# A change to a kernel

A Trainium2 kernel in raw Bass. Each change is traced through the code before it is run; then its result is given, and at the end why.

## The inputs

The reference program's inputs, by name, type and shape:

~~~text
x: float32 [2, 512, 1024]
ctx_4096: float32 [2, 1024, 1024]
g_xattn: float32 [1]
g_ffn: float32 [1]
L0_xattn_x1_scale: float32 [1]
L0_xattn_x1_zp: float32 [1]
L0_xattn_x2_scale: float32 [1]
L0_xattn_x2_zp: float32 [1]
L0_ffn_router_w: float32 [1024, 16]
L0_ffn_router_b: float32 [16]
L0_ffn_router_bias: float32 [16]
L0_ffn_ew1: float32 [16, 1024, 256]
L0_ffn_eb1: float32 [16, 256]
L0_ffn_ew2: float32 [16, 1024, 256]
L0_ffn_eb2: float32 [16, 256]
L0_ffn_ew3: float32 [16, 256, 1024]
L0_ffn_eb3: float32 [16, 1024]
L0_ffn_sw1: float32 [1024, 512]
L0_ffn_sb1: float32 [512]
L0_ffn_sw2: float32 [1024, 512]
L0_ffn_sb2: float32 [512]
L0_ffn_sw3: float32 [512, 1024]
L0_ffn_sb3: float32 [1024]
~~~

## The kernel

This version passes the check below. Parts that the changes do not touch are left out, as marked.

~~~python
import concourse.bass as bass
from concourse import mybir
from contextlib import ExitStack
F32, F16, I32, I16 = mybir.dt.float32, mybir.dt.float16, mybir.dt.int32, mybir.dt.int16
ALU = mybir.AluOpType
ACT = mybir.ActivationFunctionType
AX = mybir.AxisListType.X
P = 128
B, S, D = 2, 512, 1024
KC = D // P
NT = B * S // P
TB = NT // B
E, INTER = 16, 256
GROUPS = 4
SI = 2 * INTER
SC = SI // P
HC = INTER // P
TOPK = 2
SLOTS = TOPK
XLINKS = 3 + NT
QMAX = 255.0
HALF = 128.0
XS = 16.0
WS = 16.0
HS = 0.25
UPS = XS * WS
# ... lines 27 to 29 left out
def build(nc, x, ctx_in, g_xattn, g_ffn, x1_scale, x1_zp, x2_scale, x2_zp, router_w, router_b, router_bias,
# ... lines 31 to 35 left out
    with es:
        def sb(name, shape, dt):
            return es.enter_context(nc.sbuf_tensor(name, shape, dt))
        sems = {}
        def sem(name):
            sems[name] = es.enter_context(nc.semaphore(name))
            return sems[name]
        X = sb("X", [P, NT, D], F32)
# ... lines 44 to 46 left out
        rows = sb("rows", [P, 2, D], F32)
        areaQ = sb("areaQ", [P, 3072], F32)
        wrow = sb("wrow", [P, 2, 2 * D], F16)
        areaW = sb("areaW", [P, 8192], F32)
        SW3 = sb("SW3", [P, 2, SC, D], F16)
# ... lines 52 to 58 left out
        XT = view(areaT, 0, 8192, F16, "p (h k t) -> p h k t", h=2, k=KC)
        Q2 = view(area2, 0, 4096, F16, "p (k n) -> p k n", k=KC)
        Q1T = view(areaQ, 0, 2048, F16, "p (j k t) -> p j k t", j=TB, k=KC)
        QB = view(areaQ, 2048, 1024, F16, "p (a n) -> p a n", a=2)
        CTX0 = view(areaT, 0, 8192, F32, "p (k n) -> p k n", k=KC)
        SW = view(areaW, 0, 8192, F16, "p (h c k n) -> p h c k n", h=2, c=2 * SC, k=KC)
        HT = view(areaH, 0, 2048, F16, "p (h c t) -> p h c t", h=2, c=SC)
        W12F = ring[:, :, :].rearrange("p a n -> p (a n)").rearrange("p (k n) -> p k n", k=KC)
        W3F = [ring[:, 2 * j:2 * j + 2, :] for j in range(SLOTS)]
        W12S = [view(a, 0, 4096, F16, "p (h k n) -> p h k n", h=2, k=KC) for a in (area2, areaW)]
        W3S = [view(areaW, 4096 + 2048 * j, 2048, F16, "p (h c n) -> p h c n", h=2, c=HC) for j in range(SLOTS)]
        W3X = view(areaW, 0, 2048, F16, "p (h c n) -> p h c n", h=2, c=HC)
        HX = view(areaW, 2048, 2048, F16, "p (h c t) -> p h c t", h=2, c=HC)
# ... lines 72 to 81 stand in the diff
        RW = sb("RW", [P, KC, 2, E], F16)
        rb = sb("rb", [P, 2, E], F32)
        sbT = sb("sbT", [P, 2, SC], F32)
        sc6 = sb("sc6", [P, 8], F32)
        sc1 = sb("sc1", [6, 1], F32)
        scx = sb("scx", [6, P], F32)
        cf = sb("cf", [P, 16], F32)
        stats = sb("stats", [P, NT, 12], F32)
        mv = sb("mv", [P, NT, 2], F32)
        lnA = sb("lnA", [P, NT], F32)
        lnB = sb("lnB", [P, NT], F32)
# ... lines 93 to 97 left out
        idh = sb("idh", [P, P], F16)
        onesh = sb("onesh", [P, P], F16)
# ... lines 100 to 108 left out
        PS = es.enter_context(nc.psum_tensor("PS", [P, 8, 512], F32))
        def bank16(b):
            return PS[:, b, :].bitcast(F16).rearrange("p (k t) -> p k t", k=KC)
# ... lines 112 to 127 left out
        seen = small(E // 2, dt=F16)
        m16 = small(E)
        CE, spread = lg, t1
        sA = small(8 + E)
        sB = small(8 + E)
        GR = view(areaQ, 1024, 2048, F32, "p (j b t) -> p j b t", j=SLOTS, b=B)
# ... lines 134 to 139 stand in the diff
        DN_BANK = (6, 0, 2, 4, 6, 0, 2, 4)
        WROW = [wrow[:, i % 2, :] for i in range(NT)]
        for q in range(2):
            WROW[2 + q] = SW3[:, 0, 2 * q:2 * q + 2, :].rearrange("p a n -> p (a n)")
            WROW[TB + 2 + q] = ring[:, q, :].bitcast(F16)
        x_in = [sem(f"x_in{i}") for i in range(NT)]
        ring_in = [sem(f"ring_in{i}") for i in range(4)]
        c0_in = [sem(f"c0_in{i}") for i in range(KC)]
        small_in, bias_in = sem("small_in"), sem("bias_in")
        sc_wide, sc_T, sc_rdy = sem("sc_wide"), sem("sc_T"), sem("sc_rdy")
        consts, ident_rdy, v_chain = sem("consts"), sem("ident_rdy"), sem("v_chain")
# ... lines 151 to 158 stand in the diff
        r1_done = sem("r1_done")
        at_done, at_read = sem("at_done"), sem("at_read")
        ln_xs, ln_hi, ln_lo = sem("ln_xs"), sem("ln_hi"), sem("ln_lo")
        tk_T, tk_hi, tk_lo = sem("tk_T"), sem("tk_hi"), sem("tk_lo")
        rw_hi, rw_lo = sem("rw_hi"), sem("rw_lo")
        su_done, su_silu, su_hf, su_hi, su_lo = sem("su_done"), sem("su_silu"), sem("su_hf"), sem("su_hi"), sem("su_lo")
        sd_done, sd_read = sem("sd_done"), sem("sd_read")
        lg_done, lg_read, lg_sub, lg_exp = sem("lg_done"), sem("lg_read"), sem("lg_sub"), sem("lg_exp")
        m_rdy, cnt_done, el_rdy = sem("m_rdy"), sem("cnt_done"), sem("el_rdy")
        gate_rdy, gate_T, gateT_rdy, gd_out, g_in = sem("gate_rdy"), sem("gate_T"), sem("gateT_rdy"), sem("gd_out"), sem("g_in")
        s3_in, b3_in, eb_in = sem("s3_in"), sem("b3_in"), [sem("eb_in0"), sem("eb_in1")]
        w12_in, w12_hi, w12_lo = [sem(f"w12_in{q}") for q in range(4)], sem("w12_hi"), sem("w12_lo")
        w3_in, w3_hi, w3_lo = [sem("w3_in0"), sem("w3_in1")], sem("w3_hi"), sem("w3_lo")
        eu_done, eu_silu, eu_gated = sem("eu_done"), sem("eu_silu"), sem("eu_gated")
        eu_hf, eu_hi, eu_lo = sem("eu_hf"), sem("eu_hi"), sem("eu_lo")
        dn_done, y_rdy, y_out, rows_fin = sem("dn_done"), sem("y_rdy"), sem("y_out"), sem("rows_fin")
        further, x_chain = sem("further"), sem("x_chain")
        xw_in, xw_hi, xw_lo = [sem(f"xw_in{q}") for q in range(4)], sem("xw_hi"), sem("xw_lo")
        xw3_in, xw3_hi, xw3_lo = sem("xw3_in"), sem("xw3_hi"), sem("xw3_lo")
        xb_in, xg_rdy, xg_T, xgT_rdy = sem("xb_in"), sem("xg_rdy"), sem("xg_T"), sem("xgT_rdy")
        xgd_out, xg_in = sem("xgd_out"), sem("xg_in")
        xu_done, xu_silu, xu_gated = sem("xu_done"), sem("xu_silu"), sem("xu_gated")
        xu_hf, xu_hi, xu_lo = sem("xu_hf"), sem("xu_hi"), sem("xu_lo")
        xd_done, xd_read = sem("xd_done"), sem("xd_read")
        block = es.enter_context(nc.Block())
        CHUNKS = ([("sw", 0, c) for c in range(2 * SC)] + [("ctx", 1, k) for k in range(KC)]
# ... lines 185 to 191 left out
        def consumed(r):
            kind, b, k = CHUNKS[r]
            if kind == "ctx":
                return c_int, b * KC + k + 1
            if kind == "sw":
                return lo_done(k)
            return sw_lo, SW3_LO + k + 1
        def chosen(eng):
            eng.wait_ge(el_rdy, 1)
# ... lines 201 to 210 stand in the diff
                    sp.wait_ge(*consumed(r - 4))
                if kind == "sw":
                    w = sw1 if k % 2 == 0 else sw2
                    sp.dma_start(ring[:, r % 4, :].rearrange("p (k n) -> p k n", k=KC),
                                 w.rearrange("(k p) n -> p k n", p=P)[:, :, (k // 2) * P:(k // 2 + 1) * P])\
                        .then_inc(ring_in[r % 4], 16)
                    return
                rs = slice(k * P, (k + 1) * P)
                src = ctx_in[b, rs, :] if kind == "ctx" else sw3[rs, :]
# ... lines 220 to 227 stand in the diff
            sp.dma_start(rb[:, 1, :], router_bias.partition_broadcast(P)).then_inc(bias_in, 16)
            sp.dma_start(RW32[:, :, :], router_w.rearrange("(k p) e -> p k e", p=P)).then_inc(bias_in, 16)
            def turn_q1(i):
                sp.wait_ge(x_q, i + 1)
                if i == TB:
                    sp.wait_ge(at_done, TB)
                sp.dma_start_transpose(Q1T[:, i % TB, :, :], QB[:, i % 2, :]).then_inc(q1t_in[i % 2], 16)
            def turn_tokens(i):
                sp.wait_ge(ln_hi, i + 1)
                sp.wait_ge(ln_lo, i + 1)
# ... lines 238 to 315 left out
            for i in range(NT):
                if i < NT - 1:
                    sp.wait_ge(y_rdy, 2 * i + 2)
                    sp.dma_start(out_rows[i * P:(i + 1) * P, :], X[:, i, :]).then_inc(y_out, 16)
                    continue
                for h in range(2):
                    hs = slice(h * 512, (h + 1) * 512)
                    sp.wait_ge(y_rdy, 2 * i + h + 1)
                    sp.dma_start(out_rows[i * P:(i + 1) * P, hs], X[:, i, hs]).then_inc(y_out, 16)
            sp.wait_ge(y_out, 16 * (NT + 1))
        @block.gpsimd
        def _(pool):
            nc.gpsimd.memset(idf[:, :], 0.0).then_inc(consts, 1)
            pool.wait_ge(consts, 1)
            nc.gpsimd.affine_select(out=idf[:, :], in_=idf[:, :], compare_op=ALU.not_equal, fill=1.0, base=0,
                                    pattern=[[-1, P]], channel_multiplier=1).then_inc(ident_rdy, 1)
            nc.gpsimd.memset(idh[:, :], 0.0).then_inc(consts, 1)
            nc.gpsimd.memset(mhalf[:, :], -0.5).then_inc(consts, 1)
            nc.gpsimd.memset(onesh[:, :], 1.0).then_inc(consts, 1)
            pool.wait_ge(consts, 4)
            nc.gpsimd.affine_select(out=idh[:, :], in_=idh[:, :], compare_op=ALU.not_equal, fill=1.0, base=0,
                                    pattern=[[-1, P]], channel_multiplier=1).then_inc(ident_rdy, 1)
            nc.gpsimd.iota(iota[:, :], pattern=[[1, 32]], base=0, channel_multiplier=0,
                           allow_small_or_imprecise_dtypes=True).then_inc(consts, 1)
            nc.gpsimd.iota(desc[:, :], pattern=[[-1, E]], base=E, channel_multiplier=0,
                           allow_small_or_imprecise_dtypes=True).then_inc(consts, 1)
            def rstd(lo, n, tiles):
                pool.wait_ge(mv_rdy, tiles)
                nc.gpsimd.tensor_tensor(lnR[:, lo:lo + n], lnV[:, lo:lo + n], mhalf[:, 0:n], ALU.pow)\
# ... lines 345 to 356 stand in the diff
                pool.wait_ge(g_in, 16)
                pool.wait_ge(eu_silu, u + 1)
                nc.gpsimd.tensor_tensor(SA[:, u % 2, :], SA[:, u % 2, :], GR[:, j, b, :], ALU.mult).then_inc(eu_gated, 1)
            for u in range(8):
# ... lines 361 to 371 left out
        def _(act):
            scalars = (x1_scale, x1_zp, x2_scale, x2_zp, g_xattn, g_ffn)
            for n in range(len(scalars)):
                act.dma_start(sc1[n:n + 1, 0:1], scalars[n].rearrange("(a n) -> a n", a=1)).then_inc(small_in, 16)
            act.wait_ge(consts, 4)
            nc.scalar.activation(cf[:, 13:14], mhalf[:, 0:1], ACT.Silu)
# ... lines 378 to 384 stand in the diff
                                     scale=lnA[:, i:i + 1]).then_inc(x_int, 1)
            def quant_ctx(b, k):
                n = b * KC + k
                if b:
                    arrived(act, RING_AT["ctx", b, k])
                    src = ring[:, RING_AT["ctx", b, k] % 4, :]
                else:
                    act.wait_ge(c0_in[k], 16)
                    src = CTX0[:, k, :]
                if n >= 2:
                    act.wait_ge(q2_rdy, n - 1)
                nc.scalar.activation(QI[:, n % 2, :], src, ACT.Relu, bias=cf[:, 12:13],
                                     scale=cf[:, 2:3]).then_inc(c_int, 1)
            def hi_chunk(kind, k):
                r = RING_AT[kind, 0, k]
                arrived(act, r)
                if kind == "sw":
                    dst = SW[:, 0, k, :, :].rearrange("p k n -> p (k n)")
                else:
                    dst = SW3[:, 0, k, :]
# ... lines 405 to 423 stand in the diff
            def tk_lo_evac(i):
                act.wait_ge(tk_T, 2 * i + 2)
                nc.scalar.activation(XT[:, 1, :, i * P:(i + 1) * P], bank16(1), ACT.Copy).then_inc(tk_lo, 1)
            def su_silu_of(u):
# ... lines 428 to 430 left out
                nc.scalar.activation(SA[:, u % 2, :], PS[:, SU_BANK[u], :], ACT.Silu,
                                     bias=sbT[:, 0, u % SC:u % SC + 1], scale=1.0 / UPS).then_inc(su_silu, 1)
            def su_hi_of(u):
                act.wait_ge(su_hf, u + 1)
                if u == SC:
                    act.wait_ge(sd_done, TB)
                nc.scalar.activation(HT[:, 0, u % SC, :], SA[:, u % 2, :], ACT.Copy, scale=HS / UPS).then_inc(su_hi, 1)
            def small_work():
# ... lines 439 to 455 stand in the diff
                ln_rows(i)
                tk_hi_evac(i)
                tk_lo_evac(i)
                if i >= 2:
                    hi_chunk("sw", i + 2)
            for c in range(6, 8):
                hi_chunk("sw", c)
# ... lines 463 to 471 left out
            for k in range(4):
                quant_ctx(1, k)
            su_silu_of(2)
            quant_ctx(1, 4)
            quant_ctx(1, 5)
            su_hi_of(2)
# ... lines 478 to 483 stand in the diff
            su_hi_of(3)
            hi_chunk("sw3", 2)
            hi_chunk("sw3", 3)
# ... lines 487 to 490 left out
            def split_up_quarter(signal, count, got, j, q):
                act.wait_ge(signal, count)
                ks = slice(2 * q, 2 * q + 2)
                nc.scalar.activation(W12S[j][:, 0, ks, :], W12F[:, ks, :], ACT.Copy, scale=WS).then_inc(got, 1)
            def eu_silu_of(u):
# ... lines 496 to 503 left out
                nc.scalar.activation(SA[:, u % 2, :], PS[:, EU_BANK[u], :], ACT.Silu, bias=ebc[:, j, 0, u % 2:u % 2 + 1],
                                     scale=1.0 / UPS).then_inc(eu_silu, 1)
            def eu_hi_of(u):
                j, b, c = u // 4, u // 2 % 2, u % 2
                act.wait_ge(eu_hf, u + 1)
                nc.scalar.activation(HE[b][:, 0, j * HC + c, :], SA[:, u % 2, :], ACT.Copy, scale=HS / UPS)\
# ... lines 510 to 531 left out
            with act.If(n > SLOTS):
                act.wait_ge(eu_done, 8)
                with act.Fori(SLOTS, n) as a:
# ... lines 535 to 540 left out
                    for u in range(4):
                        act.wait_ge(xu_done, 4 * a - 8 + u + 1)
                        nc.scalar.activation(SA[:, u % 2, :], PS[:, 4 + 2 * (u % 2), :], ACT.Silu,
                                             bias=ebc[:, SLOTS, 0, u % 2:u % 2 + 1], scale=1.0 / UPS).then_inc(xu_silu, 1)
                        act.wait_ge(xu_hf, 4 * a - 8 + u + 1)
                        nc.scalar.activation(HX[:, 0, u % 2, u // 2 * S:(u // 2 + 1) * S], SA[:, u % 2, :], ACT.Copy,
                                             scale=HS / UPS).then_inc(xu_hi, 1)
# ... lines 548 to 553 left out
        def _(dve):
            chain = [0]
            def link(ins):
                chain[0] += 1
                ins.then_inc(v_chain, 1)
                dve.wait_ge(v_chain, chain[0])
            v = nc.vector
            norms = [0]
            def bn(i):
                for h in range(2):
                    ins = v.bn_stats(stats[:, i, 6 * h:6 * h + 6], X[:, i, h * 512:(h + 1) * 512])
                link(ins)
                link(v.bn_aggr(mv[:, i, :], stats[:, i, :]))
                v.tensor_scalar(lnV[:, i:i + 1], mv[:, i, 1:2], EPS, None, ALU.add).then_inc(mv_rdy, 1)
            def coefs(lo, n, scale_ap, scale, off_ap):
                sl = slice(lo, lo + n)
                norms[0] += 1
                dve.wait_ge(rstd_rdy, norms[0])
                link(v.tensor_scalar(lnA[:, sl], lnR[:, sl], scale_ap if scale_ap is not None else scale, None, ALU.mult))
                ins = v.scalar_tensor_tensor(lnB[:, sl], mv[:, sl, 0], -1.0, lnA[:, sl], ALU.mult, ALU.mult)
                if off_ap is None:
                    ins.then_inc(coef2, 1)
                    return
                link(ins)
                v.tensor_scalar(lnB[:, sl], lnB[:, sl], off_ap, None, ALU.add).then_inc(coef1, 1)
            def clamp_x(i):
                dve.wait_ge(x_int, i + 1)
                if i >= 2:
                    dve.wait_ge(q1_T, min(i - 1, TB))
                if i >= TB + 2:
                    dve.wait_ge(q1t_in[i % 2], 16)
                v.tensor_scalar(QB[:, i % 2, :], QI[:, 2 + i % 2, :], QMAX, -HALF, ALU.min, ALU.add).then_inc(x_q, 1)
            def evac_q1(i):
                dve.wait_ge(q1_T, i + 1)
                v.tensor_copy(Q1T[:, i, :, :], bank16(2 + i % 2)).then_inc(q1_rdy, 1)
            def clamp_ctx(b, k):
                dve.wait_ge(c_int, b * KC + k + 1)
# ... lines 591 to 597 stand in the diff
                if k == KC - 1:
                    ins.then_inc(s2_rdy, 1)
                else:
                    link(ins)
            def lo_chunk(kind, k):
                r = RING_AT[kind, 0, k]
                dve.wait_ge(sw_hi, (k if kind == "sw" else 2 * SC + k) + 1)
                if kind == "sw":
                    lo, hi = (SW[:, h, k, :, :].rearrange("p k n -> p (k n)") for h in (1, 0))
                else:
                    lo, hi = SW3[:, 1, k, :], SW3[:, 0, k, :]
                v.scalar_tensor_tensor(lo, ring[:, r % 4, :], WS, hi, ALU.mult, ALU.subtract).then_inc(sw_lo, 1)
            def row_terms(b):
                dve.wait_ge(r1_done, b + 1)
                v.tensor_scalar(r1[:, b * TB:(b + 1) * TB], PS[:, 3, 0:TB], cf[:, 7:8], cf[:, 6:7], ALU.mult, ALU.add)\
                    .then_inc(r1_rdy, 1)
            def shared_biases():
# ... lines 615 to 622 stand in the diff
                    .then_inc(at_read, 1)
                dve.wait_ge(at_read, i + 1)
            def ln2_lo(i):
                dve.wait_ge(ln_xs, i + 1)
                dve.wait_ge(ln_hi, i + 1)
                v.tensor_tensor(WROW[i][:, D:2 * D], rows[:, i % 2, :], WROW[i][:, 0:D], ALU.subtract)\
                    .then_inc(ln_lo, 1)
            def su_gate(u):
                dve.wait_ge(su_silu, u + 1)
                v.scalar_tensor_tensor(SA[:, u % 2, :], PS[:, SU_BANK[u] + 1, :], sbT[:, 1, u % SC:u % SC + 1],
                                       SA[:, u % 2, :], ALU.add, ALU.mult).then_inc(su_hf, 1)
            def su_low(u):
                dve.wait_ge(su_hi, u + 1)
                v.scalar_tensor_tensor(HT[:, 1, u % SC, :], SA[:, u % 2, :], HS / UPS, HT[:, 0, u % SC, :], ALU.mult,
                                       ALU.subtract).then_inc(su_lo, 1)
# ... lines 638 to 640 left out
            def sd_evac(i):
                dve.wait_ge(sd_done, i + 1)
                pb = SD_BANK[i]
                Xi = X[:, i, :].rearrange("p (h n) -> p h n", h=2)
                v.scalar_tensor_tensor(Xi, PS[:, pb:pb + 2, :], cf[:, 11:12], Xi, ALU.mult, ALU.add)\
# ... lines 646 to 721 left out
            def low_down(j):
                for q in range(HC):
                    dve.wait_ge(w3_hi, HC * j + q + 1)
                    v.scalar_tensor_tensor(W3S[j][:, 1, q, :], W3F[j][:, q, :], WS, W3S[j][:, 0, q, :], ALU.mult,
                                           ALU.subtract).then_inc(w3_lo, 1)
            def eu_gate(u):
                j = u // 4
                dve.wait_ge(eu_gated, u + 1)
                v.scalar_tensor_tensor(SA[:, u % 2, :], PS[:, EU_BANK[u] + 1, :], ebu[:, j, u % 2:u % 2 + 1],
                                       SA[:, u % 2, :], ALU.add, ALU.mult).then_inc(eu_hf, 1)
            def eu_low(u):
                j, b, c = u // 4, u // 2 % 2, u % 2
                dve.wait_ge(eu_hi, u + 1)
                v.scalar_tensor_tensor(HE[b][:, 1, j * HC + c, :], SA[:, u % 2, :], HS / UPS, HE[b][:, 0, j * HC + c, :],
                                       ALU.mult, ALU.subtract).then_inc(eu_lo, 1)
            def shared_row():
                dve.wait_ge(s3_in, 16)
                link(v.tensor_scalar(S3, S3, cf[:, 1:2], None, ALU.mult))
            def finish_rows(i):
                dve.wait_ge(ln_hi, i + 1)
                dve.wait_ge(b3_in, 32)
                link(v.scalar_tensor_tensor(X[:, i, :], X[:, i, :], r1[:, i:i + 1], S3, ALU.add, ALU.add))
                link(v.scalar_tensor_tensor(X[:, i, :], B3[0], tgate[:, 0, i:i + 1], X[:, i, :], ALU.mult, ALU.add))
                v.scalar_tensor_tensor(X[:, i, :], B3[1], tgate[:, 1, i:i + 1], X[:, i, :], ALU.mult, ALU.add)\
                    .then_inc(rows_fin, 1)
            def tile_out(i):
                pb = DN_BANK[i]
                for h in range(2):
                    hs = slice(h * 512, (h + 1) * 512)
                    dve.wait_ge(dn_done, 2 * i + h + 1)
                    v.scalar_tensor_tensor(X[:, i, hs], PS[:, pb + h, :], cf[:, 11:12], X[:, i, hs], ALU.mult, ALU.add)\
                        .then_inc(y_rdy, 1)
            dve.wait_ge(x_in[0], 16)
            bn(0)
            dve.wait_ge(small_in, 96)
            v.tensor_copy(scx[:, :], sc1[:, 0:1].to_broadcast([6, P])).then_inc(sc_wide, 1)
# ... lines 758 to 825 stand in the diff
            coefs(TB, 2, cf[:, 3:4], None, sc6[:, 1:2])
            for i in range(TB + 2, NT):
                dve.wait_ge(x_in[i], 16)
                bn(i)
            su_gate(0)
            lo_chunk("sw", 6)
            coefs(TB + 2, 2, cf[:, 3:4], None, sc6[:, 1:2])
            lo_chunk("sw", 7)
            clamp_x(TB)
            clamp_x(TB + 1)
# ... lines 836 to 838 left out
            clamp_ctx(1, 0)
            clamp_x(TB + 2)
            clamp_ctx(1, 1)
            clamp_x(TB + 3)
            for k in range(2, 4):
                clamp_ctx(1, k)
            su_gate(2)
            for k in range(4, 6):
                clamp_ctx(1, k)
            su_low(2)
            for k in range(6, KC):
                clamp_ctx(1, k)
# ... lines 851 to 892 left out
            with dve.If(n > SLOTS):
                with dve.Fori(SLOTS, n) as a:
# ... lines 895 to 906 left out
                    for u in range(4):
                        dve.wait_ge(xu_gated, 4 * a - 8 + u + 1)
                        v.scalar_tensor_tensor(SA[:, u % 2, :], PS[:, 5 + 2 * (u % 2), :], ebu[:, SLOTS, u % 2:u % 2 + 1],
                                               SA[:, u % 2, :], ALU.add, ALU.mult).then_inc(xu_hf, 1)
                        dve.wait_ge(xu_hi, 4 * a - 8 + u + 1)
                        ts = slice(u // 2 * S, (u // 2 + 1) * S)
                        v.scalar_tensor_tensor(HX[:, 1, u % 2, ts], SA[:, u % 2, :], HS / UPS, HX[:, 0, u % 2, ts], ALU.mult,
                                               ALU.subtract).then_inc(xu_lo, 1)
                    for q in range(HC):
                        dve.wait_ge(xw3_hi, 2 * a - 4 + q + 1)
                        v.scalar_tensor_tensor(W3X[:, 1, q, :], W3F[0][:, q, :], WS, W3X[:, 0, q, :], ALU.mult,
                                               ALU.subtract).then_inc(xw3_lo, 1)
                    for i in range(NT):
                        Xi = X[:, i, :].rearrange("p (h n) -> p h n", h=2)
                        dve.wait_ge(xd_done, 8 * a - 16 + i + 1)
                        linked(v.scalar_tensor_tensor(Xi, PS[:, 2 * (i % 2):2 * (i % 2) + 2, :], cf[:, 11:12], Xi, ALU.mult,
                                                      ALU.add))
                        v.scalar_tensor_tensor(X[:, i, :], B3[1], tgate[:, SLOTS, i:i + 1], X[:, i, :], ALU.mult, ALU.add)\
# ... lines 925 to 930 left out
        def _(pe):
            mm = nc.tensor.matmul
            pe.wait_ge(ident_rdy, 1)
            pe.wait_ge(sc_wide, 1)
            nc.tensor.transpose(PS[:, 3, 16:22], scx[:, :], idf[0:6, 0:6]).then_inc(sc_T, 1)
            pe.wait_ge(ident_rdy, 2)
            def transpose_q1(i):
                pe.wait_ge(x_q, i + 1)
                if i >= 2:
                    pe.wait_ge(q1_rdy, i - 1)
                if i == 1:
                    pe.wait_ge(sc_rdy, 1)
                for k in range(KC):
                    last = nc.tensor.transpose(bank16(2 + i % 2)[:, k, :], QB[:, i % 2, k * P:(k + 1) * P], idh[:, :])
# ... lines 945 to 958 stand in the diff
                else:
                    for j in range(2):
                        pe.wait_ge(q1t_in[j], 32)
                    pe.wait_ge(at_read, TB)
                for j in range(TB):
                    for k in range(KC):
                        last = mm(PS[:, 3, j:j + 1], Q1T[:, j, k, :], onesh[:, 0:1], start=(k == 0), stop=(k == KC - 1))
                last.then_inc(r1_done, 1)
            def bias_columns():
                pe.wait_ge(sbr_in, 32)
                nc.tensor.transpose(PS[:, 3, 8:16], sbr[:, :], idf[0:8, 0:8]).then_inc(sb_T, 1)
            def transpose_tokens(i):
# ... lines 971 to 975 left out
                for k in range(KC):
                    last = nc.tensor.transpose(bank16(0)[:, k, :], WROW[i][:, k * P:(k + 1) * P], idh[:, :])
                last.then_inc(tk_T, 1)
                pe.wait_ge(ln_lo, i + 1)
                if i:
                    pe.wait_ge(tk_lo, i)
                for k in range(KC):
                    last = nc.tensor.transpose(bank16(1)[:, k, :], WROW[i][:, D + k * P:D + (k + 1) * P], idh[:, :])
                last.then_inc(tk_T, 1)
            def shared_up(half, c, w, lo=0, hi=S):
                tk = slice(half * S + lo, half * S + hi)
                if half == 0 or c == 3:
                    pe.wait_ge(su_hf, half * SC + (c - 1 if half == 0 else 1))
                if half == 0:
                    pe.wait_ge(*lo_done(2 * c + w))
                for k in range(KC):
                    for n, (wp, xp) in enumerate(((0, 0), (0, 1), (1, 0))):
                        last = mm(PS[:, SU_BANK[half * SC + c] + w, lo:hi], SW[:, wp, 2 * c + w, k, :],
# ... lines 994 to 996 left out
            def first_blocks(i):
# ... lines 998 to 1010 left out
                for c in range(2):
                    for w in range(2):
                        pe.wait_ge(*lo_done(2 * c + w))
                        for k in range(KC):
                            last = mm(PS[:, 4 + 2 * c + w, tk], SW[:, 1, 2 * c + w, k, :], XT[:, 0, k, tk], start=False,
                                      stop=(k == KC - 1))
                    if i == TB - 1:
                        last.then_inc(su_done, 1)
            def shared_down(tile):
                pb, i = SD_BANK[tile], tile % TB
                for h in range(2):
                    hs = slice(h * 512, (h + 1) * 512)
                    for c in range(SC):
                        for n, (hp, wp) in enumerate(((0, 0), (1, 0), (0, 1))):
                            last = mm(PS[:, pb + h, :], HT[:, hp, c, i * P:(i + 1) * P], SW3[:, wp, c, hs],
                                      start=(c == 0 and n == 0), stop=(c == SC - 1 and n == 2))
                last.then_inc(sd_done, 1)
            def router(i):
                o = PS[:, 7, i * 2 * E:(i + 1) * 2 * E]
                for k in range(KC):
                    mm(o, XT[:, 0, k, i * P:(i + 1) * P], RW[:, k, :, :].rearrange("p h e -> p (h e)"),
                       start=(k == 0), stop=False)
                    last = mm(o[:, 0:E], XT[:, 1, k, i * P:(i + 1) * P], RW[:, k, 0, :], start=False,
# ... lines 1034 to 1075 stand in the diff
                first_blocks(i)
            for c in range(2, SC):
                for w in range(2):
# ... lines 1079 to 1096 stand in the diff
                pe.wait_ge(at_read, TB + (1, 2, 3, 1)[i])
                if i == 3:
                    pe.wait_ge(sd_read, 1)
# ... lines 1100 to 1113 left out
            mm(PS[:, 1, 0:E], onesh[:, :], seen, start=True, stop=True).then_inc(cnt_done, 1)
# ... lines 1115 to 1117 left out
            nc.tensor.transpose(PS[0:SLOTS * NT, 1, P:2 * P], gate[:, 0:SLOTS, :].rearrange("p j t -> p (j t)"), idf[:, :])\
# ... lines 1119 to 1122 left out
            def expert_up(u):
                j, b, c = u // 4, u // 2 % 2, u % 2
                if u == 0:
                    pe.wait_ge(su_hf, SC + 3)
                elif u == 1:
                    pe.wait_ge(gateT_rdy, 1)
                elif u == 2:
                    pe.wait_ge(su_hf, SC + 2)
# ... lines 1131 to 1134 left out
                for w in range(2):
                    cs = slice(w * INTER + c * P, w * INTER + (c + 1) * P)
                    for k in range(KC):
                        if k % 2 == 0 and u % 4 == 0 and w == 0:
                            pe.wait_ge(w12_lo, 4 * j + k // 2 + 1)
                        for n, (wp, xp) in enumerate(((0, 0), (0, 1), (1, 0))):
                            last = mm(PS[:, EU_BANK[u] + w, :], W12S[j][:, wp, k, cs], XT[:, xp, k, b * S:(b + 1) * S],
# ... lines 1142 to 1146 left out
            with pe.If(n > SLOTS):
                pe.wait_ge(eu_hf, 8)
                with pe.Fori(SLOTS, n) as a:
# ... lines 1150 to 1152 left out
                    for u in range(4):
                        if u >= 2:
                            pe.wait_ge(xu_hf, 4 * a - 8 + u - 1)
                        for w in range(2):
                            cs = slice(w * INTER + u % 2 * P, w * INTER + (u % 2 + 1) * P)
                            for k in range(KC):
                                for m, (wp, xp) in enumerate(((0, 0), (0, 1), (1, 0))):
                                    last = mm(PS[:, 4 + 2 * (u % 2) + w, :], W12S[0][:, wp, k, cs],
# ... lines 1161 to 1166 left out
                    for i in range(NT):
                        if i >= 2:
                            pe.wait_ge(xd_read, 8 * a - 16 + i - 1)
                        for h in range(2):
                            for c in range(HC):
                                for m, (hp, wp) in enumerate(((0, 0), (1, 0), (0, 1))):
                                    last = mm(PS[:, 2 * (i % 2) + h, :], HX[:, hp, c, i * P:(i + 1) * P],
# ... lines 1174 to 1177 left out
            def tile_down(i):
# ... lines 1179 to 1186 left out
                for h in range(2):
# ... lines 1188 to 1191 left out
                    for s, (ht, q, w3, c) in enumerate(parts):
                        for m, (hp, wp) in enumerate(((0, 0), (1, 0), (0, 1))):
                            last = mm(PS[:, DN_BANK[i] + h, :], ht[:, hp, q, ts], w3[:, wp, c, hs],
# ... lines 1195 to 1221 left out
~~~

## The check

Each version is built for the chip and then run in the instruction-level simulator with its race detector on. The run must end, and the outputs must be finite and agree with the reference within bounds. A version can fail by a data race, a semaphore race, a deadlock, NaN or inf, wrong values, a read of memory that it has not written, or a refusal by the build. The simulator fills memory that was never written with NaN and refuses most reads of bytes that still belong to an earlier tile.

## Change 1, to the kernel above

~~~diff
--- before.py
+++ after.py
@@ -72,10 +72,10 @@
         S3 = wrow[:, 0, :].bitcast(F32)
         QI = sb("QI", [P, 4, D], I16)
         S2 = sb("S2", [P, D], F16)
-        C1 = sb("C1", [P, 2, P], F16)
         sbr = sb("sbr", [8, P], F32)
         B3b = sb("B3b", [P, D], F32)
         B3 = [wrow[:, 1, :].bitcast(F32), B3b[:, :]]
+        CROW = B3b
         ebc = sb("ebc", [P, SLOTS + 1, 2, HC], F32)
         ebu = sb("ebu", [P, SLOTS + 1, HC], F32)
         RW32 = sb("RW32", [P, KC, E], F32)
@@ -134,6 +134,7 @@
         HE = [a[:, :, :].rearrange("p a n -> p (a n)").bitcast(F16).rearrange("p (h q t) -> p h q t", h=2, q=2 * HC)
               for a in (rows, QI)]
         AT_BANK = (0, 4, 6, 2, 0, 2, 4, 6)
+        CROW_BANK = (6, 4)
         SD_BANK = (0, 2, 4, 0)
         SU_BANK = (4, 6, 4, 6, 4, 2, 6, 4)
         EU_BANK = (6, 0, 2, 4, 6, 0, 2, 4)
@@ -151,8 +152,9 @@
         coef1, tanh_rdy, mv_rdy, rstd_rdy = sem("coef1"), sem("tanh_rdy"), sem("mv_rdy"), sem("rstd_rdy")
         var_eps = sem("var_eps")
         x_int, x_q, q1_T, q1_rdy = sem("x_int"), sem("x_q"), sem("q1_T"), sem("q1_rdy")
-        c_int, q2_rdy, s2_rdy, c1_rdy = sem("c_int"), sem("q2_rdy"), sem("s2_rdy"), sem("c1_rdy")
-        r1_rdy, x_r1, coef2 = sem("r1_rdy"), sem("x_r1"), sem("coef2")
+        c_int, q2_rdy, s2_rdy, crow_done = sem("c_int"), sem("q2_rdy"), sem("s2_rdy"), sem("crow_done")
+        r1_rdy, coef2, row_coef = sem("r1_rdy"), sem("coef2"), sem("row_coef")
+        crow_rdy, x0_row, x_row = sem("crow_rdy"), sem("x0_row"), sem("x_row")
         q1t_in, xt_in = [sem("q1t_in0"), sem("q1t_in1")], [sem(f"xt_in{i}") for i in range(TB)]
         sw_hi, sw_lo = sem("sw_hi"), sem("sw_lo")
         sbr_in, sb_T, sbT_rdy = sem("sbr_in"), sem("sb_T"), sem("sbT_rdy")
@@ -201,10 +203,22 @@
             return eng.value_load(nexp[0:1, 0:1], min_val=TOPK, max_val=E)
         @block.sync
         def _(sp):
-            for i in range(TB):
+            def load_tile(i):
                 sp.dma_start(X[:, i, :], x_t[i]).then_inc(x_in[i], 16)
-            for k in range(KC):
+            def load_ctx0(k):
                 sp.dma_start(CTX0[:, k, :], ctx_in[0, k * P:(k + 1) * P, :]).then_inc(c0_in[k], 16)
+            load_tile(0)
+            load_ctx0(0)
+            load_tile(1)
+            for k in range(1, 5):
+                load_ctx0(k)
+            load_tile(2)
+            load_ctx0(5)
+            load_ctx0(6)
+            load_tile(3)
+            load_ctx0(7)
+            sp.dma_start(sbr[0:SC, :], sb1.rearrange("(c p) -> c p", p=P)).then_inc(sbr_in, 16)
+            sp.dma_start(sbr[SC:2 * SC, :], sb2.rearrange("(c p) -> c p", p=P)).then_inc(sbr_in, 16)
             def load_chunk(r):
                 kind, b, k = CHUNKS[r]
                 if r >= 4:
@@ -220,8 +234,6 @@
                 sp.dma_start(ring[:, r % 4, :], src).then_inc(ring_in[r % 4], 16)
             for r in range(4):
                 load_chunk(r)
-            sp.dma_start(sbr[0:SC, :], sb1.rearrange("(c p) -> c p", p=P)).then_inc(sbr_in, 16)
-            sp.dma_start(sbr[SC:2 * SC, :], sb2.rearrange("(c p) -> c p", p=P)).then_inc(sbr_in, 16)
             for i in range(TB, NT):
                 sp.dma_start(X[:, i, :], x_t[i]).then_inc(x_in[i], 16)
             sp.dma_start(rb[:, 0, :], router_b.partition_broadcast(P)).then_inc(bias_in, 16)
@@ -345,12 +357,29 @@
                     .then_inc(rstd_rdy, 1)
             rstd(0, 1, 1)
             rstd(1, 1, 2)
-            rstd(2, 2, TB)
-            for i in range(TB):
+            def add_column_row(i):
+                pool.wait_ge(crow_rdy, i // TB + 1)
+                nc.gpsimd.tensor_tensor(X[:, i, :], X[:, i, :], CROW[:, :], ALU.add).then_inc(x_row, 1)
+            rstd(2, 1, 3)
+            rstd(3, 1, TB)
+            pool.wait_ge(x_int, TB)
+            add_column_row(1)
+            rstd(0, 1, TB + 1)
+            add_column_row(2)
+            rstd(1, 1, TB + 2)
+            add_column_row(3)
+            for i in range(2, TB):
                 rstd(i, 1, TB + i + 1)
             rstd(TB, 2, 2 * TB + 2)
             rstd(TB + 2, 2, 3 * TB)
-            for i in range(TB, NT):
+            pool.wait_ge(x_int, NT)
+            add_column_row(TB)
+            add_column_row(TB + 1)
+            rstd(TB, 1, 3 * TB + 1)
+            add_column_row(TB + 2)
+            rstd(TB + 1, 1, 3 * TB + 2)
+            add_column_row(TB + 3)
+            for i in range(TB + 2, NT):
                 rstd(i, 1, 2 * TB + i + 1)
             def gate_unit(u):
                 j, b = u // 4, u // 2 % 2
@@ -378,7 +407,7 @@
             act.wait_ge(sc_rdy, 1)
             nc.scalar.activation(cf[:, 0:2], sc6[:, 4:6], ACT.Tanh).then_inc(tanh_rdy, 1)
             def quant_x(i):
-                act.wait_ge(coef1, (1, 2, 3, 3, 4, 4, 5, 5)[i])
+                act.wait_ge(coef1, (1, 2, 3, 4, 5, 5, 6, 6)[i])
                 if i >= 2:
                     act.wait_ge(x_q, i - 1)
                 nc.scalar.activation(QI[:, 2 + i % 2, :], X[:, i, :], ACT.Relu, bias=lnB[:, i:i + 1],
@@ -405,19 +434,24 @@
                 nc.scalar.activation(dst, ring[:, r % 4, :], ACT.Copy, scale=WS).then_inc(sw_hi, 1)
             def ln_rows(i):
                 act.wait_ge(coef2, i + 1)
-                if i >= 2:
-                    act.wait_ge(ln_lo, i - 1)
-                nc.scalar.activation(rows[:, i % 2, :], X[:, i, :], ACT.Identity, bias=lnB[:, i:i + 1],
-                                     scale=lnA[:, i:i + 1]).then_inc(ln_xs, 1)
                 if i in (TB, TB + 1):
                     act.wait_ge(tk_T, 2 * TB)
                 if i >= TB + 2:
                     act.wait_ge(sw_lo, SW3_LO + SC)
                 nc.scalar.activation(WROW[i][:, 0:D], X[:, i, :], ACT.Identity, bias=lnB[:, i:i + 1],
                                      scale=lnA[:, i:i + 1]).then_inc(ln_hi, 1)
-            def evac_q1(i):
-                act.wait_ge(q1_T, i + 1)
-                nc.scalar.activation(Q1T[:, i, :, :], bank16(2 + i % 2), ACT.Copy).then_inc(q1_rdy, 1)
+                if i >= 2:
+                    act.wait_ge(ln_lo, i - 1)
+                nc.scalar.activation(rows[:, i % 2, :], X[:, i, :], ACT.Identity, bias=lnB[:, i:i + 1],
+                                     scale=lnA[:, i:i + 1]).then_inc(ln_xs, 1)
+            def column_row(b):
+                pb = CROW_BANK[b]
+                act.wait_ge(crow_done, b + 1)
+                act.wait_ge(row_coef, 1)
+                if b:
+                    act.wait_ge(x_row, TB - 1)
+                nc.scalar.activation(CROW[:, :].rearrange("p (h n) -> p h n", h=2), PS[:, pb:pb + 2, :], ACT.Copy,
+                                     scale=cf[:, 10:11]).then_inc(crow_rdy, 1)
             def tk_hi_evac(i):
                 act.wait_ge(tk_T, 2 * i + 1)
                 nc.scalar.activation(XT[:, 0, :, i * P:(i + 1) * P], bank16(0), ACT.Copy).then_inc(tk_hi, 1)
@@ -439,17 +473,17 @@
                 act.wait_ge(bias_in, 16 * 3)
                 nc.scalar.activation(RW[:, :, 0, :], RW32[:, :, :], ACT.Copy, scale=WS).then_inc(rw_hi, 1)
             act.wait_ge(tanh_rdy, 2)
+            quant_ctx(0, 0)
             quant_x(0)
-            quant_ctx(0, 0)
+            quant_ctx(0, 1)
             quant_x(1)
-            evac_q1(0)
-            quant_ctx(0, 1)
-            evac_q1(1)
+            for k in range(2, 6):
+                quant_ctx(0, k)
             quant_x(2)
-            quant_ctx(0, 2)
+            quant_ctx(0, 6)
+            quant_ctx(0, 7)
             quant_x(3)
-            for k in range(3, KC):
-                quant_ctx(0, k)
+            column_row(0)
             for c in range(4):
                 hi_chunk("sw", c)
             for i in range(TB):
@@ -478,6 +512,7 @@
             quant_ctx(1, 6)
             quant_ctx(1, 7)
             act.wait_ge(tk_T, 2 * TB)
+            column_row(1)
             su_silu_of(3)
             hi_chunk("sw3", 0)
             hi_chunk("sw3", 1)
@@ -591,7 +626,9 @@
                 if b and k == 0:
                     dve.wait_ge(at_done, TB)
                 v.tensor_scalar(Q2[:, k, :], QI[:, k % 2, :], QMAX, -HALF, ALU.min, ALU.add).then_inc(q2_rdy, 1)
-                dve.wait_ge(q2_rdy, b * KC + k + 1)
+                if b == 0:
+                    return
+                dve.wait_ge(q2_rdy, KC + k + 1)
                 if k == 0:
                     return
                 ins = v.tensor_tensor(S2[:, :], Q2[:, 0, :] if k == 1 else S2[:, :], Q2[:, k, :], ALU.add)
@@ -615,8 +652,18 @@
                 dve.wait_ge(sb_T, 1)
                 v.tensor_copy(sbT[:, 0, :], PS[:, 3, 8:8 + SC]).then_inc(sbT_rdy, 1)
                 v.tensor_scalar(sbT[:, 1, :], PS[:, 3, 8 + SC:8 + 2 * SC], UPS, None, ALU.mult).then_inc(sbT_rdy, 1)
+            def first_tile_row():
+                pb = CROW_BANK[0]
+                dve.wait_ge(crow_done, 1)
+                dve.wait_ge(x_int, 1)
+                X0 = X[:, 0, :].rearrange("p (h n) -> p h n", h=2)
+                v.scalar_tensor_tensor(X0, PS[:, pb:pb + 2, :], cf[:, 10:11], X0, ALU.mult, ALU.add).then_inc(x0_row, 1)
             def attend(i):
                 dve.wait_ge(at_done, i + 1)
+                if i == 0:
+                    dve.wait_ge(x0_row, 1)
+                else:
+                    dve.wait_ge(x_row, i)
                 pb = AT_BANK[i]
                 v.scalar_tensor_tensor(X[:, i, :].rearrange("p (h n) -> p h n", h=2), PS[:, pb:pb + 2, :], cf[:, 4:5],
                                        X[:, i, :].rearrange("p (h n) -> p h n", h=2), ALU.mult, ALU.add)\
@@ -758,68 +805,70 @@
             dve.wait_ge(sc_T, 1)
             v.tensor_copy(sc6[:, 0:6], PS[:, 3, 16:22]).then_inc(sc_rdy, 1)
             dve.wait_ge(sc_rdy, 1)
+            link(v.reciprocal(cf[:, 2:3], sc6[:, 2:3]))
+            v.tensor_copy(cf[:, 12:13], sc6[:, 3:4]).then_inc(tanh_rdy, 1)
             link(v.reciprocal(cf[:, 3:4], sc6[:, 0:1]))
             coefs(0, 1, cf[:, 3:4], None, sc6[:, 1:2])
-            link(v.reciprocal(cf[:, 2:3], sc6[:, 2:3]))
-            v.tensor_copy(cf[:, 12:13], sc6[:, 3:4]).then_inc(tanh_rdy, 1)
             dve.wait_ge(x_in[1], 16)
             bn(1)
+            clamp_ctx(0, 0)
             clamp_x(0)
             coefs(1, 1, cf[:, 3:4], None, sc6[:, 1:2])
+            evac_q1(0)
+            clamp_ctx(0, 1)
+            clamp_x(1)
+            link(v.tensor_scalar(cf[:, 8:9], sc6[:, 1:2], -1.0, HALF, ALU.mult, ALU.add))
+            clamp_ctx(0, 2)
+            evac_q1(1)
             dve.wait_ge(x_in[2], 16)
             bn(2)
-            clamp_ctx(0, 0)
-            clamp_x(1)
+            clamp_ctx(0, 3)
+            clamp_ctx(0, 4)
+            coefs(2, 1, cf[:, 3:4], None, sc6[:, 1:2])
+            dve.wait_ge(tanh_rdy, 2)
+            link(v.tensor_scalar(cf[:, 4:5], cf[:, 0:1], sc6[:, 0:1], sc6[:, 2:3], ALU.mult, ALU.mult))
+            v.tensor_scalar(cf[:, 10:11], cf[:, 4:5], cf[:, 8:9], None, ALU.mult).then_inc(row_coef, 1)
+            dve.wait_ge(row_coef, 1)
+            clamp_ctx(0, 5)
             dve.wait_ge(x_in[3], 16)
             bn(3)
-            clamp_ctx(0, 1)
-            coefs(2, 2, cf[:, 3:4], None, sc6[:, 1:2])
-            link(v.tensor_scalar(cf[:, 8:9], sc6[:, 1:2], -1.0, HALF, ALU.mult, ALU.add))
-            dve.wait_ge(consts, 6)
-            link(v.tensor_scalar(C1[:, 0, :], onesh[:, :], cf[:, 8:9], None, ALU.mult))
-            v.scalar_tensor_tensor(C1[:, 1, :], onesh[:, :], cf[:, 8:9], C1[:, 0, :], ALU.mult, ALU.subtract)\
-                .then_inc(c1_rdy, 1)
             clamp_x(2)
-            clamp_ctx(0, 2)
+            clamp_ctx(0, 6)
+            coefs(3, 1, cf[:, 3:4], None, sc6[:, 1:2])
             evac_q1(2)
+            clamp_ctx(0, 7)
             clamp_x(3)
-            clamp_ctx(0, 3)
+            first_tile_row()
             evac_q1(3)
-            clamp_ctx(0, 4)
-            clamp_ctx(0, 5)
-            dve.wait_ge(tanh_rdy, 2)
-            link(v.tensor_scalar(cf[:, 4:5], cf[:, 0:1], sc6[:, 0:1], sc6[:, 2:3], ALU.mult, ALU.mult))
-            clamp_ctx(0, 6)
+            attend(0)
+            bn(0)
             link(v.tensor_scalar(cf[:, 9:10], sc6[:, 3:4], -1.0, HALF, ALU.mult, ALU.add))
             link(v.tensor_scalar(cf[:, 7:8], cf[:, 4:5], cf[:, 9:10], None, ALU.mult))
             link(v.tensor_scalar(cf[:, 6:7], cf[:, 7:8], cf[:, 8:9], float(D), ALU.mult, ALU.mult))
             row_terms(0)
             shared_biases()
-            clamp_ctx(0, 7)
-            attend(0)
-            bn(0)
+            coefs(0, 1, None, XS, None)
             attend(1)
-            coefs(0, 1, None, XS, None)
-            bn(1)
             lo_chunk("sw", 0)
             ln2_lo(0)
+            bn(1)
+            lo_chunk("sw", 1)
+            lo_chunk("sw", 2)
             coefs(1, 1, None, XS, None)
+            lo_chunk("sw", 3)
             attend(2)
-            lo_chunk("sw", 1)
             bn(2)
             ln2_lo(1)
-            lo_chunk("sw", 2)
             coefs(2, 1, None, XS, None)
-            lo_chunk("sw", 3)
             attend(3)
+            bn(3)
             ln2_lo(2)
-            bn(3)
             link(v.tensor_scalar(cf[:, 11:12], cf[:, 1:2], 1.0 / DNS, None, ALU.mult))
             coefs(3, 1, None, XS, None)
+            lo_chunk("sw", 4)
+            ln2_lo(3)
             dve.wait_ge(x_in[TB], 16)
             bn(TB)
-            ln2_lo(3)
-            lo_chunk("sw", 4)
             dve.wait_ge(x_in[TB + 1], 16)
             bn(TB + 1)
             lo_chunk("sw", 5)
@@ -945,14 +994,20 @@
                 last.then_inc(q1_T, 1)
             def products(i, k):
                 for h in range(2):
-                    mm(PS[:, AT_BANK[i] + h, :], Q1T[:, i % TB, k, :], Q2[:, k, h * 512:(h + 1) * 512],
-                       start=(k == 0), stop=False)
-            def column_sums(i):
+                    last = mm(PS[:, AT_BANK[i] + h, :], Q1T[:, i % TB, k, :], Q2[:, k, h * 512:(h + 1) * 512],
+                              start=(k == 0), stop=(k == KC - 1))
+                if k == KC - 1:
+                    last.then_inc(at_done, 1)
+            def column_sums(k):
                 for h in range(2):
-                    for n in range(2):
-                        last = mm(PS[:, AT_BANK[i] + h, :], C1[:, n, :], S2[:, h * 512:(h + 1) * 512], start=False,
-                                  stop=(n == 1))
-                last.then_inc(at_done, 1)
+                    last = mm(PS[:, CROW_BANK[0] + h, :], onesh[:, :], Q2[:, k, h * 512:(h + 1) * 512],
+                              start=(k == 0), stop=(k == KC - 1))
+                if k == KC - 1:
+                    last.then_inc(crow_done, 1)
+            def column_row():
+                for h in range(2):
+                    last = mm(PS[:, CROW_BANK[1] + h, :], onesh[:, :], S2[:, h * 512:(h + 1) * 512], start=True, stop=True)
+                last.then_inc(crow_done, 1)
             def row_sums(b):
                 if b == 0:
                     pe.wait_ge(q1_rdy, TB)
@@ -1034,42 +1089,50 @@
                               stop=(k == KC - 1))
                 if i == NT - 1:
                     last.then_inc(lg_done, 1)
+            pe.wait_ge(consts, 4)
             transpose_q1(0)
+            pe.wait_ge(q2_rdy, 1)
+            column_sums(0)
+            pe.wait_ge(q1_rdy, 1)
+            products(0, 0)
+            pe.wait_ge(q2_rdy, 2)
+            column_sums(1)
+            products(0, 1)
             transpose_q1(1)
-            pe.wait_ge(q1_rdy, 1)
-            for k in range(2):
+            pe.wait_ge(q2_rdy, 3)
+            column_sums(2)
+            products(0, 2)
+            pe.wait_ge(q1_rdy, 2)
+            for k in range(3):
+                products(1, k)
+            for k in range(3, 6):
                 pe.wait_ge(q2_rdy, k + 1)
+                column_sums(k)
                 products(0, k)
-            pe.wait_ge(q1_rdy, 2)
-            for k in range(2):
                 products(1, k)
             transpose_q1(2)
-            pe.wait_ge(q2_rdy, 3)
-            products(0, 2)
-            products(1, 2)
+            for k in range(6, KC):
+                pe.wait_ge(q2_rdy, k + 1)
+                column_sums(k)
+                products(0, k)
+                products(1, k)
             transpose_q1(3)
             pe.wait_ge(q1_rdy, 3)
-            for k in range(3):
+            pe.wait_ge(crow_rdy, 1)
+            pe.wait_ge(x0_row, 1)
+            for k in range(4):
                 products(2, k)
-            for k in range(3, KC):
-                pe.wait_ge(q2_rdy, k + 1)
-                for i in range(TB - 1):
-                    products(i, k)
-                if k == 4:
-                    pe.wait_ge(q1_rdy, TB)
-                    bias_columns()
-                if k == 5:
-                    row_sums(0)
-            pe.wait_ge(c1_rdy, 1)
-            pe.wait_ge(s2_rdy, 1)
-            for i in range(TB - 1):
-                column_sums(i)
+            row_sums(0)
+            bias_columns()
+            for k in range(4, KC):
+                products(2, k)
             pe.wait_ge(r1_rdy, 1)
             pe.wait_ge(sbT_rdy, 2)
-            for k in range(KC):
+            for k in range(4):
                 products(TB - 1, k)
-            column_sums(TB - 1)
             transpose_tokens(0)
+            for k in range(4, KC):
+                products(TB - 1, k)
             for i in range(TB):
                 pe.wait_ge(tk_hi, i + 1)
                 pe.wait_ge(tk_lo, i + 1)
@@ -1079,18 +1142,21 @@
                     shared_up(0, c, w)
             row_sums(1)
             pe.wait_ge(q2_rdy, 2 * KC)
-            pe.wait_ge(s2_rdy, 2)
+            pe.wait_ge(s2_rdy, 1)
+            pe.wait_ge(su_hf, 3)
+            column_row()
             for i in range(TB, NT):
                 if i == TB:
                     pe.wait_ge(tk_hi, TB)
                     pe.wait_ge(tk_lo, TB)
                 if i == TB + 1:
                     pe.wait_ge(r1_rdy, B)
-                if i >= TB + 2:
-                    pe.wait_ge(su_hf, i - TB + 1)
+                if i == TB + 2:
+                    pe.wait_ge(crow_rdy, 2)
+                if i == TB + 3:
+                    pe.wait_ge(su_hf, SC)
                 for k in range(KC):
                     products(i, k)
-                column_sums(i)
             pe.wait_ge(su_lo, SC)
             pe.wait_ge(sw_lo, SW3_LO + SC)
             for i in range(TB):
~~~

### Trace

1. Hunks, in order.
 - C1 is dropped and CROW aliases B3b.
 - CROW_BANK = (6, 4).
 - New semaphores: crow_done, row_coef, crow_rdy, x0_row, x_row.
 - SP loads are interleaved and sbr moves earlier.
 - Pool gains add_column_row for tiles 1..7, and rstd is re-split.
 - quant_x takes new coef1 thresholds.
 - ln_rows writes WROW before rows. ACT's evac_q1 goes and column_row comes.
 - The ACT order changes, and column_row(1) sits before su_silu_of(3).
 - clamp_ctx skips S2 for b=0.
 - first_tile_row is added and attend has new waits.
 - The DVE order changes and `wait_ge(consts, 6)` goes.
 - On PE, products signals at_done, column_sums is rebuilt, and the order changes.

2. Arithmetic. The old form added (128-zp1)·colsum(Q2) inside PSUM, then scaled by cf4. Now cf10 = cf4·cf8 with cf8 = 128-zp1, and onesh.T @ Q2 is summed over k = 0..7. Each sum is at most 1024·128 = 131072, exact in fp32. For b=1, S2 in fp16 sums eight integers of at most 128 in magnitude, so at most 1024, exact. Tile 0 receives the row from DVE, tiles 1..3 and 4..7 from Pool. Each receives it once.

3. Norm counts. DVE bn order gives mv_rdy 1..4 for tiles 0..3, 5..8 for their second norm, 9..12 for tiles 4..7, 13..16 for the last four. Pool waits 1,2,3,4,5,6,7,8,10,12,13,14,15,16. The coefs calls run 0,1,2,3,0,1,2,3,(4,5),(6,7),4..7, the same order as rstd. coef1 reaches 1,2,3,4,5,6, which matches (1,2,3,4,5,5,6,6).

4. Do PE, DVE and ACT lock at the start? ACT: c0,x0,c1,x1,c2..c5,x2,c6,c7,x3. DVE: c0,x0,evac0,c1,x1,c2,evac1,c3,c4,coefs(2),c5,x2,c6,coefs(3),evac2,c7,x3. evac_q1(1) needs q1_T 2; transpose_q1(1) needs q2_rdy 2 and x_q 2, both already issued. quant_x(2) needs coef1 3, set after c4, which ACT issued earlier. evac_q1(2) needs transpose_q1(2), behind q2_rdy 6, q1_rdy 2 and x_q 3, all earlier on DVE. quant_x(3) needs coef1 4, set after c6. first_tile_row needs crow_done 1, behind q2_rdy 8. No cycle.

5. Middle stretch. DVE's second coefs(0) needs rstd number five, behind Pool's x_int 4 and crow_rdy 1. ACT supplies both without DVE's later work. attend(1) and attend(2) need at_done 2 and 3, issued by PE before transpose_tokens(0). attend(3) comes after ln2_lo(1), and PE reaches products(3, 4..7) once ln2_lo(0) is done. It closes.

6. X hazards. Pool's write of X[:, 1] must follow bn and quant_x: `pool.wait_ge(x_int, TB)` follows coef1, which follows bn. Tile 0: `dve.wait_ge(x_int, 1)`. attend(i) waits x_row i; tile i is Pool's i-th increment, so 1→1 and 7→7.

7. CROW reuse. column_row(1) waits x_row 3, so Pool has finished the reads for tiles 1..3. Later B3b loads belong to chosen experts, and routing depends on attend(7), which waited x_row 7. The b3 load lines themselves are left out.

8. Does ln_rows' new order expose X? finish_rows waits ln_hi but not ln_xs, and the rows write now reads X after it. ln2_lo(i) also waits `ln_xs, i + 1`, and finish_rows needs tgate, which needs every token's low half. The DVE calls for tiles 4..7 are left out, but the data dependence passes through ln_lo. WROW[4] and WROW[5] still wait tk_T 8, ahead of the write.

9. Removed consts 6. C1 was its visible reader. iota and desc are read in left-out DVE lines. Each Q7 core runs instructions in order, so completion of a later rstd or add on all cores implies both iotas are done; DVE waits on those. PE's onesh read has `pe.wait_ge(consts, 4)`, which covers the four memsets since Pool passes 4 before any iota.

10. Banks, first half. Column sums hold 6,7; tile 0 holds 0,1; tile 1 holds 4,5; transposes hold 2,3. products(2) takes 6,7 after crow_rdy 1 and x0_row 1. products(3) takes 2,3 after r1_rdy 1 and sbT_rdy 2.

11. Banks, second half. column_row uses 4,5 after su_hf 3, so shared units 0 and 2 there are read. Tile 4 uses 0,1 after tk_hi 4 and tk_lo 4, tile 5 uses 2,3 after r1_rdy 2, tile 6 uses 4,5 after crow_rdy 2, tile 7 uses 6,7 after su_hf 4. ACT's column_row(1) waits crow_done 2, which needs su_hf 3 from su_silu_of(2), already issued. No cycle.

12. Are same-bank accesses by two engines ordered? ACT's column_row(0) and DVE's first_tile_row both read banks 6,7 after crow_done 1, with nothing between them. The Trainium skill's PSUM page says such read pairs collide on silicon. Both are reads, so no data depends on the order.

13. bias_columns now follows row_sums(0). DVE's row_terms(0) reads PS[:, 3, 0:4] after r1_done 1 while PE may write PS[:, 3, 8:16]. The bytes are disjoint and nothing orders the pair. DVE first runs attend(0), bn(0) and three linked ops, so the write normally ends earlier. It is a fault only if banks are compared regardless of byte and time.

14. Semaphores. The new ones have one incrementing engine each. s2_rdy now reaches only 1, and PE waits 1. tanh_rdy is raised by two engines, but both waits ask for 2.

15. Weighing. Values, counts and progress hold. The riskiest new accesses are the unordered pairs of steps 12 and 13: one read against read, the other on disjoint columns. A bank-level rule would give a data race, a byte-level one would not. For Pool's new X writes, `dve.wait_ge(x_row, i)`, `pool.wait_ge(x_int, TB)` and `pool.wait_ge(x_int, NT)` close the hazard. The forecast leans to a pass, with a race as the main alternative.

Verdict before the run: it passes the check (chance of passing: 60 in 100).

### Result

The version failed with a data race.

~~~text
PsumBankConflict: PSUM bank conflict (core 0): DVE READ(PS) and the earlier Activation READ(PS) both use PSUM bank 6, partitions 0-31, and nothing orders them: the earlier instruction is Activation instruction #21 and engine DVE is only synchronized with Activation instructions through #20.
Prior Instruction I-530 : ACT Activation wait:S[row_coef]>=1 out=[dt.float32@B3b_set:[[1024, 128], [1, 1024]]] in=[dt.float32@PS_set+3072:[[4096, 128], [1, 1024]], 0, dt.float32@cf_set+10:[[16, 128], [1, 1]], 0] func=ActivationFunctionType.Copy  update:S[crow_rdy]++1
Current Instruction I-944 : DVE TensorScalarPtr wait:S[x_int]>=1 out=[dt.float32@X_set:[[8192, 128], [1, 1024]]] in=[dt.float32@PS_set+3072:[[4096, 128], [1, 1024]], dt.float32@cf_set+10:[[16, 128], [1, 1]], dt.float32@X_set:[[8192, 128], [1, 1024]]] op0=AluOpType.mult reverse0=False op1=AluOpType.add reverse1=False apply_transpose=False is_tensor_scalar_addr=False is_scalar_tensor_tensor=True is_tensor_tensor_scan=False negate_second_output=False  update:S[x0_row]++1
~~~

## Trying a fix

Step 12 found it: Activation #21 (I-530) and DVE I-944 both read bank 6, with DVE synchronized only through #20. DVE must also wait for `crow_rdy`. Step 13's bank 3 pair is the same slip; restoring bias-before-row-sums order, behind `q1_rdy` 4, mends it.

~~~diff
--- before.py
+++ after.py
@@ -656,4 +656,5 @@
                 pb = CROW_BANK[0]
                 dve.wait_ge(crow_done, 1)
+                dve.wait_ge(crow_rdy, 1)
                 dve.wait_ge(x_int, 1)
                 X0 = X[:, 0, :].rearrange("p (h n) -> p h n", h=2)
@@ -1123,6 +1124,7 @@
             for k in range(4):
                 products(2, k)
+            pe.wait_ge(q1_rdy, TB)
+            bias_columns()
             row_sums(0)
-            bias_columns()
             for k in range(4, KC):
                 products(2, k)
~~~

`column_row(0)` needs only DVE work that precedes `first_tile_row`, so the wait on `crow_rdy` closes no cycle, and its second increment comes later on the same engine. With the swap, `r1_done` follows both PE writes to bank 3, and `q1_rdy` 4 keeps them behind `evac_q1(3)`. The main remaining risk is a hidden conflict in left-out lines, such as reads of the iotas after the dropped `consts` wait or reuse of `B3b`. Chance of passing: 83 in 100.

The patched version passed the check.

The pass bears out the missing edge on banks 6 and 7: DVE now reads after ACT, a real cure, though the patched version was not run on a chip. The bank 3 reordering passed with it but was not tested alone. What is given up is `first_tile_row` starting without waiting for ACT's `column_row(0)`. Left over are redundant waits: DVE's on `crow_done`, PE's on `crow_rdy` before `products(2, k)`, and the `q1_rdy` wait inside `row_sums(0)`.

## Why change 1 failed

The deciding rule, from the message and the Trainium skill's PSUM page, is that two engines on one bank × quadrant must be ordered, reads and disjoint columns included. Before the change banks 6 and 7 held tile 2's product with its column term, which DVE's `attend(2)` alone read, and `bias_columns()` preceded `row_sums(0)`. On a chip the results would be harmed if the reads overlap: the page measured `PSUM_COLLISION` with mostly wrong data. This kernel on a chip: not run.

The trace in hindsight. Step 12 found the exact pair and cited the rule that such reads collide, then set it aside: "Both are reads, so no data depends on the order". Either order gives the same data, but nothing keeps the two reads from overlapping, and the check counts that PSUM bank conflict as a data race.

Step 13 made the same error for bank 3. It leaned on disjoint bytes and on timing ("the write normally ends earlier"), which no semaphore enforces. In the patched version `r1_done` covers both PE writes, as it did in the original kernel. The run stopped at banks 6 and 7, so no message ever named this second pair; the code alone shows it.

Step 15 wrongly weighed both as doubtful.

To carry over. When a change adds or moves a PSUM access, such as a second engine's read of one result or a PE write into a shared bank, demand that any two accesses by different engines to the same bank × quadrant be ordered, directly or through a chain of semaphores, read against read and disjoint columns included.
